# Score PSUM buffers regrouped by query half, auxiliary PSUM banks widened to four with a new holder record, and the score/attend issue order interleaved

A Trainium2 kernel in raw Bass, reviewed for correctness before it was run.

## The reference

~~~python
import numpy as np
import jax
import jax.numpy as jnp
def _softmax(x, axis=-1):
    return jax.nn.softmax(x, axis=axis)
def _gelu(x):
    return jax.nn.gelu(x, approximate=True)
def _silu(x):
    return jax.nn.silu(x)
def _sigmoid(x):
    return jax.nn.sigmoid(x)
def _layernorm(x, axis=-1, eps=1e-05):
    m = jnp.mean(x, axis=axis, keepdims=True)
    v = jnp.var(x, axis=axis, keepdims=True)
    return (x - m) / jnp.sqrt(v + eps)
def _scatter_add(tgt, idx, src, axis=0):
    return tgt.at[idx].add(src)
def _segment_sum(src, seg, n):
    return jax.ops.segment_sum(src, seg, n)
kernel_name = 'mk_adj_resnorm_d1_adj_r2_4d28b4'
def setup_inputs(seed: int=0):
    np.random.seed(seed)
    _w = jnp.asarray
    def _rec_inputs():
        import jax
        import jax.numpy as jnp
        _gk = jax.random.key(seed)
        x = -0.0002928 + 1 * jax.random.normal(jax.random.fold_in(_gk, 1), (8, 1024, 256), jnp.float32)
        _a = jax.random.bernoulli(jax.random.fold_in(_gk, 2), 0.0078125, (8, 1024, 1024))
        adj = _a
        return (x, adj)
    x, adj = _rec_inputs()
    def _L0_gnn_setup():
        import jax, jax.numpy as jnp
        import numpy as np
        QUERY_DIM = 256
        HEADS = 4
        DIM_HEAD = 64
        INNER = HEADS * DIM_HEAD
        B, N = (4, 1024)
        key = jax.random.key(seed)
        ks = jax.random.split(key, 6)
        s = 1.0 / np.sqrt(QUERY_DIM)
        x = jax.random.normal(ks[0], (B, N, QUERY_DIM), dtype=jnp.float32)
        adjacency_mask = jax.random.randint(ks[1], (B, N, N), 0, 2) > 0
        Wq = jax.random.normal(ks[2], (QUERY_DIM, INNER), dtype=jnp.float32) * s
        Wk = jax.random.normal(ks[3], (QUERY_DIM, INNER), dtype=jnp.float32) * s
        Wv = jax.random.normal(ks[4], (QUERY_DIM, INNER), dtype=jnp.float32) * s
        Wo = jax.random.normal(ks[5], (INNER, QUERY_DIM), dtype=jnp.float32) * (1.0 / np.sqrt(INNER))
        bo = jnp.zeros((QUERY_DIM,), dtype=jnp.float32)
        return {'x': x, 'adjacency_mask': adjacency_mask, 'Wq': Wq, 'Wk': Wk, 'Wv': Wv, 'Wo': Wo, 'bo': bo}
    _L0_gnn_all = _L0_gnn_setup()
    _L0_gnn_in = {k: v for k, v in _L0_gnn_all.items() if k in ('Wq', 'Wk', 'Wv', 'Wo', 'bo')}
    del _L0_gnn_all
    return {'x': x, 'adj': adj, 'L0_gnn_Wq': _L0_gnn_in['Wq'], 'L0_gnn_Wk': _L0_gnn_in['Wk'], 'L0_gnn_Wv': _L0_gnn_in['Wv'], 'L0_gnn_Wo': _L0_gnn_in['Wo'], 'L0_gnn_bo': _L0_gnn_in['bo']}
def reference(x, adj, L0_gnn_Wq, L0_gnn_Wk, L0_gnn_Wv, L0_gnn_Wo, L0_gnn_bo):
    import jax
    import jax.numpy as jnp
    def _L0_gnn_ref(x, adjacency_mask, Wq, Wk, Wv, Wo, bo):
        import jax, jax.numpy as jnp
        import numpy as np
        QUERY_DIM = 256
        HEADS = 4
        DIM_HEAD = 64
        INNER = HEADS * DIM_HEAD
        B, N = (4, 1024)
        scale = DIM_HEAD ** (-0.5)
        def split_heads(t):
            b, n, _ = t.shape
            return t.reshape(b, n, HEADS, DIM_HEAD).transpose(0, 2, 1, 3)
        q = split_heads(x @ Wq)
        k = split_heads(x @ Wk)
        v = split_heads(x @ Wv)
        sim = jnp.einsum('bhid,bhjd->bhij', q, k) * scale
        neg = -jnp.finfo(sim.dtype).max
        sim = jnp.where(adjacency_mask[:, None, :, :], sim, neg)
        attn = jax.nn.softmax(sim, axis=-1)
        out = jnp.einsum('bhij,bhjd->bhid', attn, v)
        out = out.transpose(0, 2, 1, 3).reshape(x.shape[0], x.shape[1], INNER)
        return out @ Wo + bo
    x = _layernorm(x + _L0_gnn_ref(x, adj, L0_gnn_Wq, L0_gnn_Wk, L0_gnn_Wv, L0_gnn_Wo, L0_gnn_bo), axis=-1)
    return x
_drawn_inputs = setup_inputs
def setup_inputs(seed=0):
    import zlib
    import numpy as np
    out = dict(_drawn_inputs(seed))
    spreads = {'L0_gnn_bo': (0.0, 0.1)}
    factors = {}
    for name, (base, spread) in spreads.items():
        noise = np.random.default_rng([zlib.crc32(name.encode()), seed]).standard_normal(out[name].shape)
        drawn = base * np.exp(spread * noise) if base else spread * noise
        out[name] = jnp.asarray(drawn.astype(out[name].dtype))
    for name, factor in factors.items():
        out[name] = (out[name] * factor).astype(out[name].dtype)
    return out
~~~

## The kernel before

This version passed the check below.

~~~python
from contextlib import ExitStack
import concourse.bass as bass
from concourse import mybir
F32 = mybir.dt.float32
F32R = mybir.dt.float32r
BF16 = mybir.dt.bfloat16
U8 = mybir.dt.uint8
ALU = mybir.AluOpType
ACT = mybir.ActivationFunctionType
AX_X = mybir.AxisListType.X
P = 128
HALF = 512
BIG = 2.0 ** 100
EPS = 1e-5
def slot_plan(pp):
    plan = [[[] for _ in range(6)] for _ in range(8)]
    maxima = [("max", (i, h, f)) for i in range(8) for h in range(2) for f in range(2)]
    for s, places in MAXIMA:
        for at in places:
            plan[s][at].append(maxima.pop(0))
    assert not maxima
    for kind, idx, s, at in MORE[pp]:
        plan[s][at].append((kind, idx))
    return plan
MAXIMA = [(1, (2, 3, 4, 5))] + [(s, (1, 2, 3, 4, 5)) for s in range(2, 7)] + [(7, (1, 2, 3))]
MORE = [
    [("v", 3, 1, 0), ("l", 0, 2, 5), ("l", 1, 3, 0), ("prj", 0, 4, 0), ("prj", 1, 5, 0), ("prj", 2, 6, 0),
     ("prj", 3, 7, 0), ("mt", 0, 7, 5), ("mt", 1, 7, 5), ("o", 0, 6, 5), ("o", 1, 7, 2)],
    [("o", 2, 0, 0), ("o", 3, 0, 0), ("fin", 0, 1, 0), ("l", 0, 2, 5), ("l", 1, 3, 0), ("v", 0, 3, 2), ("prj", 0, 4, 0),
     ("prj", 1, 5, 0), ("prj", 2, 6, 0), ("prj", 3, 7, 0), ("mt", 0, 7, 5), ("mt", 1, 7, 5), ("v", 1, 5, 2), ("v", 2, 7, 2)],
]
PARTS = [["a0", "a1", "s00", "s01", "s10", "s11"]] + [["s00", "s01", "s10", "s11", "a0", "a1"]] * 7
PLANS = [slot_plan(0), slot_plan(1)]
class AuxBanks:
    def __init__(self, banks):
        self.banks, self.n, self.reader = banks, 0, [None, None]
    def take(self, engine, reader):
        k = self.n % 2
        self.n += 1
        if self.reader[k] is not None:
            engine.wait_ge(*self.reader[k])
        self.reader[k] = reader
        return self.banks[k]
def masked_attention_residual_norm(nc, xt, x, adj, adjt, wq, wk, wv, wo, bo, out):
    B, N, D = x.shape
    H = 4
    DH = D // H
    PAIRS = H // 2
    T = N // P
    KT = D // P
    SCALE = DH ** -0.5
    RING = 4
    assert T == 8 and KT == 2 and DH == 64 and PAIRS == 2 and N == 2 * HALF
    xt_v = xt.rearrange("b (k p) n -> b p k n", p=P)
    x_v = x.rearrange("b (t p) d -> b p t d", p=P)
    out_v = out.rearrange("b (t p) d -> b p t d", p=P)
    adj_v = adj.rearrange("b (c t p) n -> b c p t n", p=P, t=2)
    adjt_v = adjt.rearrange("b (c t p) n -> b c p t n", p=P, t=2)
    w_v = [w.rearrange("(k p) n -> p k n", p=P) for w in (wq, wk, wv, wo)]
    with ExitStack() as ctx:
        def sb(name, shape, dt=F32):
            return ctx.enter_context(nc.sbuf_tensor(name, shape, dt))
        def psum(name, shape):
            return ctx.enter_context(nc.psum_tensor(name, shape, F32))
        def sem(name):
            return ctx.enter_context(nc.semaphore(name))
        w_sb = [sb(f"w{n}", [P, KT, D]) for n in ("q", "k", "v", "o")]
        bias_row = sb("bias_row", [P, D])
        ident = sb("ident", [P, P])
        ident0 = sb("ident0", [P, P])
        ones = sb("ones", [P, DH])
        eps = sb("eps", [P, 1])
        two = sb("two", [P, 1])
        xt_sb = sb("xt_sb", [P, KT, N])
        adj_u8 = [sb(f"adj_u8_{i}", [P, 2, N], U8) for i in range(2)]
        mask_n = sb("mask_n", [P, T, N], BF16)
        mask_t = sb("mask_t", [P, T, N], BF16)
        q1 = [sb(f"q1_{i}", [P, 2, N], F32R) for i in range(2)]
        k1 = [sb(f"k1_{i}", [P, 2, N], F32R) for i in range(2)]
        q2 = [sb(f"q2_{i}", [P, 2, N], F32R) for i in range(2)]
        k2 = [sb(f"k2_{i}", [P, 2, N], F32R) for i in range(2)]
        hi = [sb("q_hi", [P, N], F32R), sb("k_hi", [P, N], F32R)]
        lo = [sb("q_lo", [P, N], F32R), sb("k_lo", [P, N], F32R)]
        v_sb = sb("v_sb", [P, T, D])
        probs = [sb(f"probs{i}", [P, 2, N]) for i in range(RING)]
        psums = sb("psums", [P, 2, N])
        ot = sb("ot", [P, PAIRS, N])
        sums = sb("sums", [P, N])
        rsum = sb("rsum", [P, N])
        y = sb("y", [P, T, D])
        mx = sb("mx", [P, T, 2, 2])
        m = sb("m", [P, T, 2])
        stats = sb("stats", [P, T, 6])
        mv = sb("mv", [P, T, 2])
        std = sb("std", [P, T])
        rstd = sb("rstd", [P, T])
        st = [psum(f"st{h}", [P, 2, HALF]) for h in range(2)]
        ot_ps = psum("ot_ps", [P, 2, HALF])
        aux = [psum(f"aux{i}", [P, HALF]) for i in range(2)]
        names = ("w_in bias_in xt_in adj_in0 adj_in1 x_in out_st op_in w_pool apart ident_set const_set sel_set "
                 "st_full pv_done max_full mt_full prj_full v_full l_full o_full "
                 "masked max_red m_done lo_done r_done n_done l_copied r_near newton y_sum y_stat y_aggr y_rstd y_done "
                 "p_ready hi_done mrow_done v_ready ot_raw conv std_done sum_done xb_done")
        S = {n: sem(n) for n in names.split()}
        adj_in = [S["adj_in0"], S["adj_in1"]]
        def n_unit(s, j, h):
            return s * 16 + (2 * j + h + 1)
        def n_tile(s, j):
            return s * T + (j + 1)
        def n_max(s, i, h, f):
            return s * 32 + (4 * i + 2 * h + f + 1)
        def n_half(s, f):
            return s * 2 + (f + 1)
        def n_row(s, f):
            return s * 4 + (2 * f + 2)
        def n_prj(s, k):
            return s * 4 + (k + 1)
        def n_four(b, c):
            return b * 4 + (c + 1)
        def n_conv(b, c, transposed):
            return b * 8 + (4 * transposed + c + 1)
        def reader_of(kind, idx, b, pp):
            s = b * 2 + pp
            if kind == "max":
                return S["max_red"], n_max(s + 1, *idx)
            if kind == "mt":
                return S["mrow_done"], n_row(s + 1, idx)
            if kind == "prj":
                return S["lo_done"], n_prj(s + 2, idx)
            if kind == "v":
                return S["v_ready"], n_four(b + 1 if pp else b, idx)
            if kind == "l":
                return S["l_copied"], n_half(s - 1, idx)
            return S["y_sum"], n_four(b - 1, idx)
        def present(kind, idx, b, pp, first, last):
            if kind in ("max", "mt"):
                return not (last and pp == 1)
            if kind == "prj":
                return not last
            if kind == "v":
                return not (last and pp == 1)
            if kind == "l":
                return not (first and pp == 0)
            return not first
        def drive(engine, body):
            body(0, True, False)
            with engine.Fori(1, B - 1) as b:
                body(b, False, False)
            body(B - 1, False, True)
        def wait_apart(engine, semaphore, value):
            engine.wait_ge(semaphore, value)
            if not isinstance(value, int):
                engine.sem_inc(S["apart"], 1)
        block = ctx.enter_context(nc.Block())
        @block.sync
        def _(sp):
            def load_adj(b, c, transposed):
                g = 4 * transposed + c
                if not (isinstance(b, int) and b == 0 and g < 2):
                    wait_apart(sp, S["conv"], b * 8 + (g - 1))
                src = (adjt_v if transposed else adj_v)[b, c]
                sp.dma_start(adj_u8[g % 2][:], src).then_inc(adj_in[g % 2], 16)
            def load_ops(s, par):
                sp.wait_ge(S["hi_done"], n_prj(s, 3))
                sp.wait_ge(S["lo_done"], n_prj(s, 3))
                if not isinstance(s, int) or s >= 2:
                    sp.wait_ge(S["st_full"], n_unit(s - 2, T - 1, 1))
                lohalf, hihalf = slice(0, DH), slice(DH, P)
                for src, dst in (
                    (hi[0][lohalf, :], q1[par][lohalf, 0]), (lo[0][lohalf, :], q1[par][hihalf, 0]),
                    (hi[1][lohalf, :], k1[par][lohalf, 0]), (hi[1][lohalf, :], k1[par][hihalf, 0]),
                    (lo[0][hihalf, :], q1[par][lohalf, 1]), (hi[0][hihalf, :], q1[par][hihalf, 1]),
                    (hi[1][hihalf, :], k1[par][lohalf, 1]), (hi[1][hihalf, :], k1[par][hihalf, 1]),
                    (hi[0][lohalf, :], q2[par][lohalf, 0]), (lo[1][lohalf, :], k2[par][lohalf, 0]),
                    (hi[0][hihalf, :], q2[par][hihalf, 1]), (lo[1][hihalf, :], k2[par][hihalf, 1]),
                ):
                    sp.dma_start(dst.bitcast(F32), src.bitcast(F32)).then_inc(S["op_in"], 16)
            def store(b):
                for f in range(2):
                    wait_apart(sp, S["y_done"], b * T + (T // 2) * (f + 1))
                    h = slice(f * T // 2, (f + 1) * T // 2)
                    sp.dma_start(out_v[b][:, h], y[:, h]).then_inc(S["out_st"], 16)
            def body(b, first, last):
                if not last:
                    wait_apart(sp, S["v_full"], n_four(b, 3))
                    sp.dma_start(xt_sb[:], xt_v[b + 1]).then_inc(S["xt_in"], 16)
                    for c in range(4):
                        load_adj(b + 1, c, False)
                load_ops_next = not last
                if load_ops_next:
                    load_ops(b * 2 + 2, 0)
                if not first:
                    store(b - 1)
                    wait_apart(sp, S["out_st"], b * 32)
                sp.dma_start(y[:], x_v[b]).then_inc(S["x_in"], 16)
                if not last:
                    for c in range(4):
                        load_adj(b + 1, c, True)
                    load_ops(b * 2 + 3, 1)
            sp.dma_start(xt_sb[:], xt_v[0]).then_inc(S["xt_in"], 16)
            for n in range(4):
                sp.dma_start(w_sb[n][:], w_v[n]).then_inc(S["w_in"], 16)
            sp.dma_start(bias_row[:], bo.rearrange("(a d) -> a d", a=1).to_broadcast([P, D])).then_inc(S["bias_in"], 16)
            for c in range(4):
                load_adj(0, c, False)
            load_ops(0, 0)
            for c in range(4):
                load_adj(0, c, True)
            load_ops(1, 1)
            drive(nc.sync, body)
            store(B - 1)
            sp.wait_ge(S["out_st"], B * 32)
        @block.tensor
        def _(pe):
            banks = AuxBanks(aux)
            def scores(s, pp, j, h, f):
                if h == 0 and f == 0 and j == 0:
                    pe.wait_ge(S["mrow_done"], n_row(s, 1))
                if f == 0 and not (isinstance(s, int) and s == 0 and j == 0):
                    pe.wait_ge(S["p_ready"], s * 16 + (2 * j + h - 1))
                js, fs = slice(j * P, (j + 1) * P), slice(f * HALF, (f + 1) * HALF)
                nc.tensor.matmul(st[h][:, f], k1[pp][:, h, js], q1[pp][:, h, fs], start=True, stop=False)
                last = nc.tensor.matmul(st[h][:, f], k2[pp][:, h, js], q2[pp][:, h, fs], start=False, stop=True)
                if f == 1:
                    last.then_inc(S["st_full"], 1)
            def attend(s, pp, j, f):
                if f == 0:
                    pe.wait_ge(S["p_ready"], n_unit(s, j, 1))
                    if j % 2 == 0 and pp == 0:
                        pe.wait_ge(S["v_ready"], s * 2 + (j // 2 + 1))
                    if j == 0 and not (isinstance(s, int) and s == 0):
                        pe.wait_ge(S["ot_raw"], n_half(s - 1, 1))
                fs = slice(f * HALF, (f + 1) * HALF)
                for h in range(2):
                    c = (pp * 2 + h) * DH
                    last = nc.tensor.matmul(ot_ps[h * DH:(h + 1) * DH, f], v_sb[:, j, c:c + DH],
                                            probs[j % RING][:, h, fs], start=(j == 0), stop=(j == T - 1))
                if f == 1:
                    last.then_inc(S["pv_done"], 1)
            def item(kind, idx, b, pp):
                s = b * 2 + pp
                bank = banks.take(pe, reader_of(kind, idx, b, pp))
                if kind == "max":
                    i, h, f = idx
                    par = (pp + 1) % 2
                    if i == 0 and h == 0 and f == 0:
                        pe.wait_ge(S["op_in"], s * 192 + 384)
                    nc.tensor.matmul(bank[:], q1[par][:, h, i * P:(i + 1) * P], k1[par][:, h, f * HALF:(f + 1) * HALF],
                                     start=True, stop=True).then_inc(S["max_full"], 1)
                elif kind == "mt":
                    if idx == 0:
                        pe.wait_ge(S["m_done"], s + 2)
                    for t in range(4):
                        last = nc.tensor.transpose(bank[0:2, t * P:(t + 1) * P], m[:, 4 * idx + t, :], ident[:])
                    last.then_inc(S["mt_full"], 1)
                elif kind == "prj":
                    which, f = idx // 2, idx % 2
                    par = pp
                    if idx == 0 and par == 0:
                        pe.wait_ge(S["xt_in"], b * 16 + 32)
                    for k in range(KT):
                        last = nc.tensor.matmul(bank[:], w_sb[which][:, k, par * P:(par + 1) * P],
                                                xt_sb[:, k, f * HALF:(f + 1) * HALF], start=(k == 0), stop=(k == KT - 1))
                    last.then_inc(S["prj_full"], 1)
                elif kind == "v":
                    for t in range(2):
                        j = 2 * idx + t
                        for k in range(KT):
                            last = nc.tensor.matmul(bank[:, t * D:(t + 1) * D], xt_sb[:, k, j * P:(j + 1) * P],
                                                    w_sb[2][:, k, :], start=(k == 0), stop=(k == KT - 1))
                    last.then_inc(S["v_full"], 1)
                elif kind == "l":
                    if idx == 0:
                        pe.wait_ge(S["sum_done"], (s - 1) * (T - 1) + (T - 1))
                    for h in range(2):
                        last = nc.tensor.matmul(bank[h * DH:(h + 1) * DH, :], ones[:], psums[:, h, idx * HALF:(idx + 1) * HALF],
                                                start=True, stop=True)
                    last.then_inc(S["l_full"], 1)
                else:
                    if idx == 0:
                        pe.wait_ge(S["n_done"], b * 2)
                    for t in range(2):
                        i = 2 * idx + t
                        for k in range(KT):
                            last = nc.tensor.matmul(bank[:, t * D:(t + 1) * D], ot[:, k, i * P:(i + 1) * P],
                                                    w_sb[3][:, k, :], start=(k == 0), stop=(k == KT - 1))
                    last.then_inc(S["o_full"], 1)
            def body(b, first, last):
                for pp in range(2):
                    s = b * 2 + pp
                    for j in range(T):
                        for g, part in enumerate(PARTS[j]):
                            if part[0] == "s":
                                scores(s, pp, j, int(part[1]), int(part[2]))
                            elif j > 0:
                                attend(s, pp, j - 1, int(part[1]))
                            elif not (first and pp == 0):
                                attend(s - 1, 1 - pp, T - 1, int(part[1]))
                            for kind, idx in PLANS[pp][j][g]:
                                if kind != "fin" and present(kind, idx, b, pp, first, last):
                                    item(kind, idx, b, pp)
            pe.wait_ge(S["w_in"], 64)
            pe.wait_ge(S["xt_in"], 16)
            pe.wait_ge(S["const_set"], 3)
            for k in range(4):
                item("prj", k, -1, 0)
            for c in range(3):
                item("v", c, -1, 1)
            for k in range(4):
                item("prj", k, -1, 1)
            for i in range(T):
                for h in range(2):
                    for f in range(2):
                        item("max", (i, h, f), -1, 1)
            for f in range(2):
                item("mt", f, -1, 1)
            pe.wait_ge(S["sel_set"], 8)
            drive(nc.tensor, body)
            attend(2 * B - 1, 1, T - 1, 0)
            attend(2 * B - 1, 1, T - 1, 1)
            for f in range(2):
                item("l", f, B, 0)
            for c in range(4):
                item("o", c, B, 0)
        @block.vector
        def _(dve):
            banks = AuxBanks(aux)
            banks.reader = [None, None]
            def bank_of():
                k = banks.n % 2
                banks.n += 1
                return aux[k]
            def mask(s, j, h):
                dve.wait_ge(S["st_full"], n_unit(s, j, h))
                nc.vector.tensor_tensor(out=st[h][:], in0=st[h][:],
                                        in1=mask_t[:, j, :].rearrange("p (a n) -> p a n", a=2),
                                        op=ALU.add).then_inc(S["masked"], 1)
            def norm(b, c):
                for t in range(2 * c, 2 * c + 2):
                    nc.vector.bn_stats(stats[:, t, :], y[:, t, :]).then_inc(S["y_stat"], 1)
            def finish(b):
                wait_apart(dve, S["y_stat"], b * T + T)
                for t in range(T):
                    nc.vector.bn_aggr(mv[:, t, :], stats[:, t, :]).then_inc(S["y_aggr"], 1)
                dve.wait_ge(S["std_done"], b + 1)
                nc.vector.reciprocal(rstd[:], std[:]).then_inc(S["y_rstd"], 1)
                dve.wait_ge(S["y_rstd"], b + 1)
                for t in range(T):
                    nc.vector.tensor_scalar(y[:, t, :], y[:, t, :], mv[:, t, 0:1], rstd[:, t:t + 1],
                                            ALU.subtract, ALU.mult).then_inc(S["y_done"], 1)
            def item(kind, idx, b, pp):
                s = b * 2 + pp
                bank = bank_of()
                if kind == "max":
                    i, h, f = idx
                    if h == 0 and f == 0 and i % 2 == 0:
                        dve.wait_ge(S["conv"], n_conv(b + pp, i // 2, False))
                    if i == 0 and h == 0 and f == 0 and not (isinstance(s, int) and s < 0):
                        dve.wait_ge(S["m_done"], s + 1)
                    wait_apart(dve, S["max_full"], n_max(s + 1, i, h, f))
                    nc.vector.tensor_tensor_reduce(
                        out=bank[:], in0=bank[:], in1=mask_n[:, i, f * HALF:(f + 1) * HALF], scale=1.0,
                        scalar=-3.0e38, op0=ALU.add, op1=ALU.max, accum_out=mx[:, i, h, f:f + 1]).then_inc(S["max_red"], 1)
                    if i == T - 1 and h == 1 and f == 1:
                        dve.wait_ge(S["max_red"], n_max(s + 1, i, h, f))
                        if not (isinstance(s, int) and s < 0):
                            dve.wait_ge(S["mt_full"], n_half(s, 1))
                        nc.vector.tensor_reduce(m[:], mx[:], AX_X, ALU.max).then_inc(S["m_done"], 1)
                elif kind == "prj":
                    which, f = idx // 2, idx % 2
                    fs = slice(f * HALF, (f + 1) * HALF)
                    if idx == 0 and not (isinstance(s, int) and s < -1):
                        dve.wait_ge(S["op_in"], s * 192 + 384)
                    dve.wait_ge(S["hi_done"], n_prj(s + 2, idx))
                    nc.vector.tensor_tensor(out=lo[which][:, fs], in0=bank[:], in1=hi[which][:, fs].bitcast(F32),
                                            op=ALU.subtract).then_inc(S["lo_done"], 1)
                elif kind == "o":
                    if idx == 0:
                        dve.wait_ge(S["xb_done"], b)
                    dve.wait_ge(S["o_full"], n_four(b - 1, idx))
                    ys = y[:, 2 * idx:2 * idx + 2, :]
                    nc.vector.tensor_tensor(out=ys, in0=bank[:].rearrange("p (t d) -> p t d", t=2), in1=ys,
                                            op=ALU.add).then_inc(S["y_sum"], 1)
                    dve.wait_ge(S["y_sum"], n_four(b - 1, idx))
                    norm(b - 1, idx)
            def body(b, first, last):
                for pp in range(2):
                    s = b * 2 + pp
                    for j in range(T):
                        for g, part in enumerate(PARTS[j]):
                            if part == "s01" and pp == 0 and j % 2 == 0:
                                dve.wait_ge(S["conv"], n_conv(b, j // 2, True))
                            if part in ("s01", "s11"):
                                mask(s, j, int(part[1]))
                            for kind, idx in PLANS[pp][j][g]:
                                if not present(kind, idx, b, pp, first, last):
                                    continue
                                if kind == "fin":
                                    finish(b - 1)
                                else:
                                    item(kind, idx, b, pp)
            dve.wait_ge(S["ident_set"], 1)
            for par in range(2):
                nc.vector.memset(q2[par][DH:P, 0, :].bitcast(F32), 0.0).then_inc(S["sel_set"], 1)
                nc.vector.memset(q2[par][0:DH, 1, :].bitcast(F32), 0.0).then_inc(S["sel_set"], 1)
                nc.vector.tensor_copy(k2[par][DH:P, 0, :], ident[DH:P, DH:DH + 1].to_broadcast([DH, N])).then_inc(S["sel_set"], 1)
                nc.vector.tensor_copy(k2[par][0:DH, 1, :], ident[0:DH, 1:2].to_broadcast([DH, N])).then_inc(S["sel_set"], 1)
            for k in range(4):
                item("prj", k, -1, 0)
            for c in range(3):
                item("v", c, -1, 1)
            for k in range(4):
                item("prj", k, -1, 1)
            for i in range(T):
                for h in range(2):
                    for f in range(2):
                        item("max", (i, h, f), -1, 1)
            for f in range(2):
                item("mt", f, -1, 1)
            drive(nc.vector, body)
            for f in range(2):
                item("l", f, B, 0)
            for c in range(4):
                item("o", c, B, 0)
            finish(B - 1)
        @block.scalar
        def _(act):
            banks = AuxBanks(aux)
            def bank_of():
                k = banks.n % 2
                banks.n += 1
                return aux[k]
            def convert(b, c, transposed):
                g = 4 * transposed + c
                act.wait_ge(adj_in[g % 2], b * 64 + 16 * (g // 2 + 1))
                if not (isinstance(b, int) and b == 0):
                    if transposed:
                        act.wait_ge(S["masked"], n_unit(b * 2 - 1, 2 * c + 1, 1))
                    else:
                        act.wait_ge(S["max_red"], n_max(b * 2 - 1, 2 * c + 1, 1, 1))
                dst = (mask_t if transposed else mask_n)[:, 2 * c:2 * c + 2, :]
                nc.scalar.activation(dst, adj_u8[g % 2][:], ACT.Copy, bias=-BIG, scale=BIG).then_inc(S["conv"], 1)
            def exp(s, pp, j, h):
                if h == 0 and not (isinstance(s, int) and s == 0 and j < RING):
                    act.wait_ge(S["pv_done"], s * T + (j - RING + 1))
                    if j < RING:
                        act.wait_ge(S["sum_done"], s * (T - 1) + min(j - RING + T, T - 1) - (T - 1))
                    else:
                        act.wait_ge(S["sum_done"], s * (T - 1) + max(j - RING, 1))
                act.wait_ge(S["masked"], n_unit(s, j, h))
                nc.scalar.activation(probs[j % RING][:, h, :].rearrange("p (a n) -> p a n", a=2), st[h][:],
                                     ACT.Exp, scale=SCALE).then_inc(S["p_ready"], 1)
            def item(kind, idx, b, pp):
                s = b * 2 + pp
                bank = bank_of()
                if kind == "mt":
                    act.wait_ge(S["mt_full"], n_half(s + 1, idx))
                    if idx == 0 and isinstance(s, int) and s < 0:
                        act.wait_ge(S["sel_set"], 8)
                    par = (pp + 1) % 2
                    fs = slice(idx * HALF, (idx + 1) * HALF)
                    nc.scalar.mul(q2[par][DH:DH + 2, 0, fs], bank[0:2, :], -1.0).then_inc(S["mrow_done"], 1)
                    nc.scalar.mul(q2[par][0:2, 1, fs], bank[0:2, :], -1.0).then_inc(S["mrow_done"], 1)
                elif kind == "prj":
                    which, f = idx // 2, idx % 2
                    if idx == 0 and not (isinstance(s, int) and s < -1):
                        act.wait_ge(S["op_in"], s * 192 + 384)
                    act.wait_ge(S["prj_full"], n_prj(s + 2, idx))
                    nc.scalar.copy(hi[which][:, f * HALF:(f + 1) * HALF], bank[:]).then_inc(S["hi_done"], 1)
                elif kind == "l":
                    act.wait_ge(S["l_full"], n_half(s - 1, idx))
                    if idx == 0 and not (isinstance(s, int) and s == 1):
                        act.wait_ge(S["n_done"], s - 1)
                    nc.scalar.copy(sums[:, idx * HALF:(idx + 1) * HALF], bank[:]).then_inc(S["l_copied"], 1)
                    if idx == 1:
                        act.wait_ge(S["l_copied"], n_half(s - 1, 1))
                        nc.scalar.activation(rsum[:], sums[:], ACT.Ln).then_inc(S["r_near"], 1)
                        act.wait_ge(S["r_near"], (s - 1) * 2 + 1)
                        nc.scalar.activation(rsum[:], rsum[:], ACT.Exp, scale=-1.0).then_inc(S["r_near"], 1)
                elif kind == "v":
                    bb = b + 1 if pp else b
                    act.wait_ge(S["v_full"], n_four(bb, idx))
                    if not (isinstance(bb, int) and bb == 0):
                        act.wait_ge(S["pv_done"], n_tile(bb * 2 - 1, 2 * idx + 1))
                    nc.scalar.copy(v_sb[:, 2 * idx:2 * idx + 2, :], bank[:].rearrange("p (t d) -> p t d", t=2)).then_inc(S["v_ready"], 1)
            def deviation(b):
                act.wait_ge(S["y_aggr"], b * T + T)
                nc.scalar.activation(std[:], mv[:, :, 1], ACT.Sqrt, bias=eps[:, 0:1], scale=1.0).then_inc(S["std_done"], 1)
            def body(b, first, last):
                for pp in range(2):
                    s = b * 2 + pp
                    for j in range(T):
                        for g, part in enumerate(PARTS[j]):
                            if part in ("s01", "s11"):
                                exp(s, pp, j, int(part[1]))
                            if part == "a1" and j == 0 and not (first and pp == 0):
                                raw_step(b, pp, first)
                            for kind, idx in PLANS[pp][j][g]:
                                if not present(kind, idx, b, pp, first, last):
                                    continue
                                if kind == "fin":
                                    deviation(b - 1)
                                else:
                                    item(kind, idx, b, pp)
                        if not last:
                            if pp == 0 and j >= 4:
                                convert(b + 1, j - 4, False)
                            if pp == 1 and j % 2 == 1:
                                convert(b + 1, j // 2, True)
            def raw_step(b, pp, first):
                s = b * 2 + pp - 1
                q = 1 - pp
                act.wait_ge(S["pv_done"], n_tile(s, T - 1))
                if q == 0 and not first:
                    act.wait_ge(S["o_full"], b * 4)
                for f in range(2):
                    nc.scalar.copy(ot[:, q, f * HALF:(f + 1) * HALF], ot_ps[:, f]).then_inc(S["ot_raw"], 1)
            act.wait_ge(S["const_set"], 3)
            convert(0, 0, False)
            convert(0, 1, False)
            for k in range(4):
                item("prj", k, -1, 0)
            convert(0, 2, False)
            convert(0, 3, False)
            for c in range(3):
                item("v", c, -1, 1)
            for k in range(4):
                item("prj", k, -1, 1)
            for i in range(T * 4):
                bank_of()
            for c in range(4):
                convert(0, c, True)
            for f in range(2):
                item("mt", f, -1, 1)
            drive(nc.scalar, body)
            raw_step(B, 0, False)
            for f in range(2):
                item("l", f, B, 0)
            deviation(B - 1)
        @block.gpsimd
        def _(pool):
            nc.gpsimd.memset(ones[:], 1.0).then_inc(S["const_set"], 1)
            nc.gpsimd.memset(eps[:], EPS).then_inc(S["const_set"], 1)
            nc.gpsimd.memset(two[:], 2.0).then_inc(S["const_set"], 1)
            nc.gpsimd.memset(ident0[:], 1.0).then_inc(S["w_pool"], 1)
            pool.wait_ge(S["w_pool"], 1)
            nc.gpsimd.affine_select(out=ident[:], in_=ident0[:], compare_op=ALU.is_equal, fill=0.0, base=0,
                                    pattern=[[-1, P]], channel_multiplier=1).then_inc(S["ident_set"], 1)
            pool.wait_ge(S["bias_in"], 16)
            def normalise(s, pp):
                def link(n):
                    pool.wait_ge(S["newton"], s * 3 + n)
                pool.wait_ge(S["r_near"], s * 2 + 2)
                nc.gpsimd.tensor_tensor(out=sums[:], in0=sums[:], in1=rsum[:], op=ALU.mult).then_inc(S["newton"], 1)
                link(1)
                nc.gpsimd.tensor_tensor(out=sums[:], in0=two[:, 0:1].to_broadcast([P, N]), in1=sums[:], op=ALU.subtract).then_inc(S["newton"], 1)
                link(2)
                nc.gpsimd.tensor_tensor(out=rsum[:], in0=rsum[:], in1=sums[:], op=ALU.mult).then_inc(S["newton"], 1)
                link(3)
                pool.wait_ge(S["ot_raw"], n_half(s, 1))
                nc.gpsimd.tensor_tensor(out=ot[:, pp, :], in0=ot[:, pp, :], in1=rsum[:], op=ALU.mult).then_inc(S["n_done"], 1)
            def body(b, first, last):
                for pp in range(2):
                    s = b * 2 + pp
                    for j in range(1, T):
                        pool.wait_ge(S["p_ready"], n_unit(s, j, 1))
                        if j == 1:
                            if not (first and pp == 0):
                                pool.wait_ge(S["l_full"], n_half(s - 1, 1))
                        else:
                            pool.wait_ge(S["sum_done"], s * (T - 1) + (j - 1))
                        in0 = probs[0] if j == 1 else psums
                        nc.gpsimd.tensor_tensor(out=psums[:], in0=in0[:], in1=probs[j % RING][:], op=ALU.add).then_inc(S["sum_done"], 1)
                        if j == 3 and not (first and pp == 0):
                            normalise(s - 1, 1 - pp)
                    if pp == 1:
                        pool.wait_ge(S["x_in"], b * 16 + 16)
                        nc.gpsimd.tensor_tensor(out=y[:], in0=y[:], in1=bias_row[:].rearrange("p (a d) -> p a d", a=1).to_broadcast([P, T, D]),
                                                op=ALU.add).then_inc(S["xb_done"], 1)
            drive(nc.gpsimd, body)
            normalise(2 * B - 1, 1)
_OUT = ((8, 1024, 256), "float32")
def kernel(x, adj, L0_gnn_Wq, L0_gnn_Wk, L0_gnn_Wv, L0_gnn_Wo, L0_gnn_bo):
    import numpy as _np
    import concourse.bacc as _bacc
    from concourse import mybir as _mybir
    from concourse.bass_utils import run_bass_kernel_spmd as _run
    nc = _bacc.Bacc("TRN2", target_bir_lowering=False, num_devices=1)
    x, adj = _np.asarray(x), _np.asarray(adj)
    sent = {
        "xt": x.transpose(0, 2, 1), "x": x, "adj": adj, "adjt": adj.transpose(0, 2, 1),
        "wq": L0_gnn_Wq, "wk": L0_gnn_Wk, "wv": L0_gnn_Wv, "wo": L0_gnn_Wo, "bo": L0_gnn_bo,
    }
    arrays, args = {}, []
    for name, a in sent.items():
        a = _np.ascontiguousarray(a)
        arrays[f"in_{name}_dram"] = a
        args.append(nc.dram_tensor(f"in_{name}_dram", a.shape, _mybir.dt.from_np(a.dtype), kind="ExternalInput").ap())
    args.append(nc.dram_tensor("out_0_dram", _OUT[0], _mybir.dt.from_np(_np.dtype(_OUT[1])), kind="ExternalOutput").ap())
    masked_attention_residual_norm(nc, *args)
    r = _run(nc, [arrays], core_ids=[0])
    return r.results[0]["out_0_dram"]
~~~

## The change

The score tile shrinks from one two-bank buffer per head to one single-bank buffer per query half, with masking, exponential and signalling done per 512-column unit. This frees two PSUM banks, so the auxiliary work (row maxima, projections, transposes, denominators, output projection) rotates over four banks instead of two. The two attend halves are placed between the score pairs so that TensorE has work while the previous scores are masked and exponentiated. The bank rotation now records which item holds each bank and restates that item relative to the loop index on entering the loop.

~~~diff
--- before.py
+++ after.py
@@ -28,20 +28,22 @@
      ("prj", 3, 7, 0), ("mt", 0, 7, 5), ("mt", 1, 7, 5), ("o", 0, 6, 5), ("o", 1, 7, 2)],
     [("o", 2, 0, 0), ("o", 3, 0, 0), ("fin", 0, 1, 0), ("l", 0, 2, 5), ("l", 1, 3, 0), ("v", 0, 3, 2), ("prj", 0, 4, 0),
      ("prj", 1, 5, 0), ("prj", 2, 6, 0), ("prj", 3, 7, 0), ("mt", 0, 7, 5), ("mt", 1, 7, 5), ("v", 1, 5, 2), ("v", 2, 7, 2)],
 ]
-PARTS = [["a0", "a1", "s00", "s01", "s10", "s11"]] + [["s00", "s01", "s10", "s11", "a0", "a1"]] * 7
+PARTS = [["a0", "s00", "s01", "a1", "s10", "s11"]] + [["s00", "s01", "a0", "s10", "s11", "a1"]] * 7
 PLANS = [slot_plan(0), slot_plan(1)]
 class AuxBanks:
     def __init__(self, banks):
-        self.banks, self.n, self.reader = banks, 0, [None, None]
-    def take(self, engine, reader):
-        k = self.n % 2
+        self.banks, self.n, self.held_by = banks, 0, [None] * len(banks)
+    def next(self):
         self.n += 1
-        if self.reader[k] is not None:
-            engine.wait_ge(*self.reader[k])
-        self.reader[k] = reader
-        return self.banks[k]
+        return self.banks[(self.n - 1) % len(self.banks)]
+    def take(self, item):
+        k = self.n % len(self.banks)
+        before, self.held_by[k] = self.held_by[k], item
+        return self.next(), before
+    def enter_loop(self, b):
+        self.held_by = [(kind, idx, b - 1, pp) for kind, idx, _, pp in self.held_by]
 def masked_attention_residual_norm(nc, xt, x, adj, adjt, wq, wk, wv, wo, bo, out):
     B, N, D = x.shape
     H = 4
     DH = D // H
@@ -93,19 +95,19 @@
         stats = sb("stats", [P, T, 6])
         mv = sb("mv", [P, T, 2])
         std = sb("std", [P, T])
         rstd = sb("rstd", [P, T])
-        st = [psum(f"st{h}", [P, 2, HALF]) for h in range(2)]
+        st = [psum(f"st{f}", [P, HALF]) for f in range(2)]
         ot_ps = psum("ot_ps", [P, 2, HALF])
-        aux = [psum(f"aux{i}", [P, HALF]) for i in range(2)]
+        aux = [psum(f"aux{i}", [P, HALF]) for i in range(4)]
         names = ("w_in bias_in xt_in adj_in0 adj_in1 x_in out_st op_in w_pool apart ident_set const_set sel_set "
                  "st_full pv_done max_full mt_full prj_full v_full l_full o_full "
                  "masked max_red m_done lo_done r_done n_done l_copied r_near newton y_sum y_stat y_aggr y_rstd y_done "
                  "p_ready hi_done mrow_done v_ready ot_raw conv std_done sum_done xb_done")
         S = {n: sem(n) for n in names.split()}
         adj_in = [S["adj_in0"], S["adj_in1"]]
-        def n_unit(s, j, h):
-            return s * 16 + (2 * j + h + 1)
+        def n_unit(s, j, h, f):
+            return s * 32 + (4 * j + 2 * h + f + 1)
         def n_tile(s, j):
             return s * T + (j + 1)
         def n_max(s, i, h, f):
             return s * 32 + (4 * i + 2 * h + f + 1)
@@ -141,12 +143,16 @@
                 return not (last and pp == 1)
             if kind == "l":
                 return not (first and pp == 0)
             return not first
-        def drive(engine, body):
+        def drive(engine, body, banks=None):
             body(0, True, False)
             with engine.Fori(1, B - 1) as b:
+                if banks is not None:
+                    banks.enter_loop(b)
                 body(b, False, False)
+            if banks is not None:
+                banks.enter_loop(B - 1)
             body(B - 1, False, True)
         def wait_apart(engine, semaphore, value):
             engine.wait_ge(semaphore, value)
             if not isinstance(value, int):
@@ -163,9 +169,9 @@
             def load_ops(s, par):
                 sp.wait_ge(S["hi_done"], n_prj(s, 3))
                 sp.wait_ge(S["lo_done"], n_prj(s, 3))
                 if not isinstance(s, int) or s >= 2:
-                    sp.wait_ge(S["st_full"], n_unit(s - 2, T - 1, 1))
+                    sp.wait_ge(S["st_full"], n_unit(s - 2, T - 1, 1, 1))
                 lohalf, hihalf = slice(0, DH), slice(DH, P)
                 for src, dst in (
                     (hi[0][lohalf, :], q1[par][lohalf, 0]), (lo[0][lohalf, :], q1[par][hihalf, 0]),
                     (hi[1][lohalf, :], k1[par][lohalf, 0]), (hi[1][lohalf, :], k1[par][hihalf, 0]),
@@ -215,18 +221,16 @@
             banks = AuxBanks(aux)
             def scores(s, pp, j, h, f):
                 if h == 0 and f == 0 and j == 0:
                     pe.wait_ge(S["mrow_done"], n_row(s, 1))
-                if f == 0 and not (isinstance(s, int) and s == 0 and j == 0):
-                    pe.wait_ge(S["p_ready"], s * 16 + (2 * j + h - 1))
+                if not (isinstance(s, int) and s == 0 and j == 0 and h == 0):
+                    pe.wait_ge(S["p_ready"], n_unit(s, j, h, f) - 2)
                 js, fs = slice(j * P, (j + 1) * P), slice(f * HALF, (f + 1) * HALF)
-                nc.tensor.matmul(st[h][:, f], k1[pp][:, h, js], q1[pp][:, h, fs], start=True, stop=False)
-                last = nc.tensor.matmul(st[h][:, f], k2[pp][:, h, js], q2[pp][:, h, fs], start=False, stop=True)
-                if f == 1:
-                    last.then_inc(S["st_full"], 1)
+                nc.tensor.matmul(st[f][:], k1[pp][:, h, js], q1[pp][:, h, fs], start=True, stop=False)
+                nc.tensor.matmul(st[f][:], k2[pp][:, h, js], q2[pp][:, h, fs], start=False, stop=True).then_inc(S["st_full"], 1)
             def attend(s, pp, j, f):
+                pe.wait_ge(S["p_ready"], n_unit(s, j, 1, f))
                 if f == 0:
-                    pe.wait_ge(S["p_ready"], n_unit(s, j, 1))
                     if j % 2 == 0 and pp == 0:
                         pe.wait_ge(S["v_ready"], s * 2 + (j // 2 + 1))
                     if j == 0 and not (isinstance(s, int) and s == 0):
                         pe.wait_ge(S["ot_raw"], n_half(s - 1, 1))
@@ -238,9 +242,11 @@
                 if f == 1:
                     last.then_inc(S["pv_done"], 1)
             def item(kind, idx, b, pp):
                 s = b * 2 + pp
-                bank = banks.take(pe, reader_of(kind, idx, b, pp))
+                bank, before = banks.take((kind, idx, b, pp))
+                if before is not None:
+                    pe.wait_ge(*reader_of(*before))
                 if kind == "max":
                     i, h, f = idx
                     par = (pp + 1) % 2
                     if i == 0 and h == 0 and f == 0:
@@ -314,9 +320,9 @@
                         item("max", (i, h, f), -1, 1)
             for f in range(2):
                 item("mt", f, -1, 1)
             pe.wait_ge(S["sel_set"], 8)
-            drive(nc.tensor, body)
+            drive(nc.tensor, body, banks)
             attend(2 * B - 1, 1, T - 1, 0)
             attend(2 * B - 1, 1, T - 1, 1)
             for f in range(2):
                 item("l", f, B, 0)
@@ -324,17 +330,11 @@
                 item("o", c, B, 0)
         @block.vector
         def _(dve):
             banks = AuxBanks(aux)
-            banks.reader = [None, None]
-            def bank_of():
-                k = banks.n % 2
-                banks.n += 1
-                return aux[k]
-            def mask(s, j, h):
-                dve.wait_ge(S["st_full"], n_unit(s, j, h))
-                nc.vector.tensor_tensor(out=st[h][:], in0=st[h][:],
-                                        in1=mask_t[:, j, :].rearrange("p (a n) -> p a n", a=2),
+            def mask(s, j, h, f):
+                dve.wait_ge(S["st_full"], n_unit(s, j, h, f))
+                nc.vector.tensor_tensor(out=st[f][:], in0=st[f][:], in1=mask_t[:, j, f * HALF:(f + 1) * HALF],
                                         op=ALU.add).then_inc(S["masked"], 1)
             def norm(b, c):
                 for t in range(2 * c, 2 * c + 2):
                     nc.vector.bn_stats(stats[:, t, :], y[:, t, :]).then_inc(S["y_stat"], 1)
@@ -349,9 +349,9 @@
                     nc.vector.tensor_scalar(y[:, t, :], y[:, t, :], mv[:, t, 0:1], rstd[:, t:t + 1],
                                             ALU.subtract, ALU.mult).then_inc(S["y_done"], 1)
             def item(kind, idx, b, pp):
                 s = b * 2 + pp
-                bank = bank_of()
+                bank = banks.next()
                 if kind == "max":
                     i, h, f = idx
                     if h == 0 and f == 0 and i % 2 == 0:
                         dve.wait_ge(S["conv"], n_conv(b + pp, i // 2, False))
@@ -387,12 +387,12 @@
                 for pp in range(2):
                     s = b * 2 + pp
                     for j in range(T):
                         for g, part in enumerate(PARTS[j]):
-                            if part == "s01" and pp == 0 and j % 2 == 0:
+                            if part == "s00" and pp == 0 and j % 2 == 0:
                                 dve.wait_ge(S["conv"], n_conv(b, j // 2, True))
-                            if part in ("s01", "s11"):
-                                mask(s, j, int(part[1]))
+                            if part[0] == "s":
+                                mask(s, j, int(part[1]), int(part[2]))
                             for kind, idx in PLANS[pp][j][g]:
                                 if not present(kind, idx, b, pp, first, last):
                                     continue
                                 if kind == "fin":
@@ -425,35 +425,31 @@
             finish(B - 1)
         @block.scalar
         def _(act):
             banks = AuxBanks(aux)
-            def bank_of():
-                k = banks.n % 2
-                banks.n += 1
-                return aux[k]
             def convert(b, c, transposed):
                 g = 4 * transposed + c
                 act.wait_ge(adj_in[g % 2], b * 64 + 16 * (g // 2 + 1))
                 if not (isinstance(b, int) and b == 0):
                     if transposed:
-                        act.wait_ge(S["masked"], n_unit(b * 2 - 1, 2 * c + 1, 1))
+                        act.wait_ge(S["masked"], n_unit(b * 2 - 1, 2 * c + 1, 1, 1))
                     else:
                         act.wait_ge(S["max_red"], n_max(b * 2 - 1, 2 * c + 1, 1, 1))
                 dst = (mask_t if transposed else mask_n)[:, 2 * c:2 * c + 2, :]
                 nc.scalar.activation(dst, adj_u8[g % 2][:], ACT.Copy, bias=-BIG, scale=BIG).then_inc(S["conv"], 1)
-            def exp(s, pp, j, h):
-                if h == 0 and not (isinstance(s, int) and s == 0 and j < RING):
+            def exp(s, pp, j, h, f):
+                if h == 0 and f == 0 and not (isinstance(s, int) and s == 0 and j < RING):
                     act.wait_ge(S["pv_done"], s * T + (j - RING + 1))
                     if j < RING:
                         act.wait_ge(S["sum_done"], s * (T - 1) + min(j - RING + T, T - 1) - (T - 1))
                     else:
                         act.wait_ge(S["sum_done"], s * (T - 1) + max(j - RING, 1))
-                act.wait_ge(S["masked"], n_unit(s, j, h))
-                nc.scalar.activation(probs[j % RING][:, h, :].rearrange("p (a n) -> p a n", a=2), st[h][:],
+                act.wait_ge(S["masked"], n_unit(s, j, h, f))
+                nc.scalar.activation(probs[j % RING][:, h, f * HALF:(f + 1) * HALF], st[f][:],
                                      ACT.Exp, scale=SCALE).then_inc(S["p_ready"], 1)
             def item(kind, idx, b, pp):
                 s = b * 2 + pp
-                bank = bank_of()
+                bank = banks.next()
                 if kind == "mt":
                     act.wait_ge(S["mt_full"], n_half(s + 1, idx))
                     if idx == 0 and isinstance(s, int) and s < 0:
                         act.wait_ge(S["sel_set"], 8)
@@ -490,10 +486,10 @@
                 for pp in range(2):
                     s = b * 2 + pp
                     for j in range(T):
                         for g, part in enumerate(PARTS[j]):
-                            if part in ("s01", "s11"):
-                                exp(s, pp, j, int(part[1]))
+                            if part[0] == "s":
+                                exp(s, pp, j, int(part[1]), int(part[2]))
                             if part == "a1" and j == 0 and not (first and pp == 0):
                                 raw_step(b, pp, first)
                             for kind, idx in PLANS[pp][j][g]:
                                 if not present(kind, idx, b, pp, first, last):
@@ -526,9 +522,9 @@
                 item("v", c, -1, 1)
             for k in range(4):
                 item("prj", k, -1, 1)
             for i in range(T * 4):
-                bank_of()
+                banks.next()
             for c in range(4):
                 convert(0, c, True)
             for f in range(2):
                 item("mt", f, -1, 1)
@@ -562,9 +558,9 @@
             def body(b, first, last):
                 for pp in range(2):
                     s = b * 2 + pp
                     for j in range(1, T):
-                        pool.wait_ge(S["p_ready"], n_unit(s, j, 1))
+                        pool.wait_ge(S["p_ready"], n_unit(s, j, 1, 1))
                         if j == 1:
                             if not (first and pp == 0):
                                 pool.wait_ge(S["l_full"], n_half(s - 1, 1))
                         else:
~~~

## The check

The check is the build for the chip, then a run in the instruction-level simulator with its race detector on. The run must end, and the outputs must be finite and agree with the reference within bounds. The ways it can end:

A. it passes
B. a data race: two accesses to the same memory (SBUF, PSUM or DRAM) that nothing orders, a PSUM bank conflict among them
C. a semaphore race: a wait that different increments can meet, or an increment or clear that is not ordered with a wait and can change what the wait sees
D. deadlock or hang: instructions wait on each other for ever, whether the build finds the cycle, the simulator stops, or the run times out
E. NaN or inf turns up in an output or on the way
F. wrong values: finite, but they differ from the reference by more than the check allows
G. a read of memory that was never written or still holds another tile's data, or an access out of bounds
H. the build refuses the kernel: no space, an operand or instruction that the hardware rules do not allow, or a check of the builder such as low-precision accumulation
I. the chip stops the program with an error

## The review, before the run

**PSUM space.** `st` takes 2 banks, `ot_ps` 2 and `aux` 4. That is 8 banks, the whole PSUM.

**Score banks.**
- `n_unit` is now `s*32 + 4j+2h+f+1`. PE, DVE and ACT all walk units in the order s00, s01, s10, s11.
- `st[f]` was last used two units earlier. `pe.wait_ge(S["p_ready"], n_unit(s, j, h, f) - 2)` is exactly the count after that unit's exp.
- The only units excused are s=0, j=0, h=0, the first use of each bank. Unit (0,0,1,0) waits for 1.
- ACT waits `masked` and DVE waits `st_full` at the same unit, so the in-place mask is ordered too.
- `st_full` now comes from every closing matmul, 32 per s. `load_ops` waits for `n_unit(s - 2, T - 1, 1, 1)`, the last one.
- Every other `n_unit` user (`convert`, Pool, `attend`) carries the fourth index.

**Attend.**
- `n_unit(s, j, 1, f)` covers both heads of half f, because ACT is in order.
- At slot 0, `a0` may read columns 0–511 while ACT writes columns 512–1023 of head 1. These bytes are disjoint.
- `pv_done` still follows f=1. `exp` checks it at h=0, f=0, before any write to the reused `probs` slot.
- Pool waits for the full tile.
- `ot_raw` is still checked at j=0, f=0, before the first overwrite of `ot_ps`.

**Auxiliary rotation (least trusted).**
- PE, DVE and ACT must agree on bank numbers. The preamble has 4+3+4+32+2 = 45 items on each engine; ACT skips the maxima with 32 `next()` calls.
- A full body has 64 maxima + 11 + 13 = 88 items, and `fin` takes no bank. 88 is a multiple of 4.
- Body 0 lacks two `l` and four `o`, so it has 82. The loop begins at 127 and leaves at 215, both 3 mod 4.
- The last four items of body 0 and of a loop body are the same: `v` 2, `max` (7,1,1), `mt` 0, `mt` 1, all with pp=1.
- `enter_loop(b)` restates them at b−1. The `v` reader becomes `n_four(b,2)` and the max reader `n_max(2b,7,1,1)`, both correct on every trip.
- After the loop, `enter_loop(B - 1)` gives b=6, the last trip.
- The tail order o2, o3, l0, l1, then l0, l1, o0–o3 also names the right holders. For example, tail o0 waits `l_copied` 29.

**Deadlock.** PE, DVE and ACT follow one slot order, so each wait between them must point to an earlier place.
- s10 needs exp (j,0,0), which ACT issues before `raw_step` at slot 0.
- `raw_step` now sits at g=3. It needs PE's `a1` at g=3 and, for pair 0, o2/o3 at g=0.
- Those o items wait on banks held by o1 and `max` (7,1,1) of the previous pair.
- `v` 0/1/2 at slots 3/5/7 need `pv_done` of tiles 1/3/5, finished at slots 2/4/6 g=5.
- `convert(…, False)` for c=0..3 needs maxima 7, 15, 23, 31, in slots 2, 4, 5, 7, and runs after slots 4–7.
- Pool's j=1 needs `l_full` from slot 3, and exp needs that sum only from j=4.

**Semaphores.** `st_full`, `masked` and `p_ready` each have one in-order incrementing engine. They end at 512, while `op_in` already reached 3072.

**Mask.** The transposed `conv` wait moved to `s00`, now the first mask of the tile. Mask reuse waits for unit (2c+1,1,1).

**Shapes and hardware rules.** All new operands are [128,512]. Each score group is alone in its bank, so its `start=True` clears nothing live, as the Trainium skill's PSUM page describes for zero regions. DVE has one PSUM input. Instructions that newly carry a loop-valued wait are matmuls of kinds that already did.

**Numerics.** The same masking, scale and accumulation are applied, only in smaller pieces. No new uninitialised read appears: every auxiliary reader reads only what its producer wrote.

Chances: A 91%, B 3%, C 1%, D 2%, E 0.5%, F 1%, G 0.5%, H 0.8%, I 0.2%.

Forecast: A.

## The result

The version passed the check.

## Why

The check passed, so the new orderings held in the simulator with its race detector on. No version with a part left out is shown, so what follows about slips is reasoned from the code and was not run.

**Score banks.** Each `st[f]` is written by TensorE, changed in place by VectorE and read by ScalarE. All three take the units in the order s00, s01, s10, s11, and bank f comes round every second unit. `pe.wait_ge(S["p_ready"], n_unit(s, j, h, f) - 2)` is therefore the count after the exp of the bank's previous user. Only the first use of each bank is excused, by `s == 0 and j == 0 and h == 0`. Excusing all of j == 0 instead would have let the matmul of unit (0, 0, 1, 0) overwrite scores that VectorE and ScalarE were still using.

**Counts.** `n_unit` grew from 16 to 32 per s, and the increments grew with it. Every closing score matmul now carries `.then_inc(S["st_full"], 1)`, every `mask` increments `masked` and every `exp` increments `p_ready`. Keeping the old `if f == 1` around the `st_full` increment would have left that semaphore at half its waited value, and VectorE would have stopped early in the run.

**The mask wait.** The first mask of a tile is now s00, and the `conv` wait moved with it: `if part == "s00" and pp == 0 and j % 2 == 0`. Left at s01, the s00 mask of an even tile would have read `mask_t` with no direct wait on its conversion.

**Auxiliary rotation.** Three engines must agree on the bank of every item. The preamble has 45 items, body 0 has 82 and each later loop body has 88. The loop starts at count 127. Since 88 is a multiple of 4, the rotation leaves each trip at the bank where it entered, so holders recorded once can be right for all six trips. With a body length that was not a multiple of 4, the engines would still agree on the banks, since each engine's loop code is traced once, but the recorded holders would name the wrong items from the second trip on.

**Holders across the loop edge.** At the edge the four banks hold `v` 2, `max` (7,1,1), `mt` 0 and `mt` 1. `enter_loop` restates them as items of trip b - 1, so the waits grow with the trip. The earlier version kept body 0's waits as constants inside the loop. With two banks only the `mt` items were held there, and `pe.wait_ge(S["mrow_done"], n_row(s, 1))` before the first score covered both. With four banks, `v` 2 and a maximum are held as well. They would then be ordered only indirectly, through ScalarE's program order and through `m_done`. Whether the detector would accept that was not run.

**Progress.** `raw_step` moved to g = 3 of slot 0 with `a1`. ScalarE issues the exps of s00 and s01 before it, so TensorE's s10 and s11 can proceed. The `o_full` wait in `raw_step` needs items at g = 0. `attend` overwrites `ot_ps` only in slot 1, after `ot_raw`.

**Probability tiles.** `attend` at half f waits for `n_unit(s, j, 1, f)`, which covers both heads of the columns it reads. `exp` checks `pv_done` before its first write to a reused slot.

The evidence does not settle whether the interleaving is faster, or which of the restated waits were strictly needed.

## On a chip

A simulator pass shows neither the speed nor the real overlap of the engines. The Trainium skill's page on PSUM says that two engines in one bank and quadrant at once raise an error on the chip and can spoil data, so the semaphore order on `st` and `aux` would have to hold there too. No chip run is shown.

## The review in hindsight

The forecast was right. The step that decided it was the item count on each engine: 45, 82 and 88, with the loop entered and left at 3 mod 4, followed by naming the four holders at the loop edge and evaluating their readers after `enter_loop`. The score-bank check was also worked with the actual `- 2` offset and its exemption.

The review did not compare this with the earlier version, whose waits on the holders at the loop edge stayed constant inside the loop. It therefore verified the restated waits without saying why four banks make them matter more than two did. That is a gap in explanation and did not affect the forecast.

## What to carry to other kernels

When a buffer rotation is widened and a loop body is traced once, count the items before and inside the loop modulo the new bank count, on every engine that keeps its own counter. List which items hold each buffer at the loop edge and check that the waits on them grow with the trip. When a unit of work is split, check that its increments and the wait formulas count the same pieces, and that the guards on its first use moved to the new first piece.
